# A change to a kernel

A Trainium2 kernel in raw Bass. Each change is traced through the code before it is run; then its result is given, and at the end why.

## The inputs

From the reference program:

~~~python
kernel_name = 'mk_seq_preln_d2_jaxref_r8_71c4a5'
~~~

The reference program's inputs, by name, type and shape:

~~~text
L0_attn_hidden_states: float32 [4, 512, 256]
L0_attn_W_in: float32 [4384, 256]
L0_attn_conv_w: float32 [2304, 4]
L0_attn_conv_b: float32 [2304]
L0_attn_dt_bias: float32 [32]
L0_attn_A_log: float32 [32]
L0_attn_D_param: float32 [32]
L0_attn_norm_w: float32 [2048]
L0_attn_W_out: float32 [256, 2048]
L0_ffn_w1: float32 [704, 256]
L0_ffn_w2: float32 [704, 256]
L0_ffn_w3: float32 [256, 704]
L1_attn_W_qkv: float32 [256, 768]
L1_attn_W_o: float32 [256, 256]
L1_ffn_gate_w: float32 [64, 256]
L1_ffn_e_bias: float32 [64]
L1_ffn_w1: float32 [64, 128, 256]
L1_ffn_w2: float32 [64, 256, 128]
L1_ffn_shared_up_w: float32 [512, 256]
L1_ffn_shared_down_w: float32 [256, 512]
~~~

## The kernel

This version passes the check below. Parts that the changes do not touch are left out, as marked.

~~~python
from contextlib import ExitStack
import numpy as np
import concourse.bass as bass
from concourse import mybir
ALU = mybir.AluOpType
ACT = mybir.ActivationFunctionType
AX = mybir.AxisListType
F32 = mybir.dt.float32
F16 = mybir.dt.float16
BF16 = mybir.dt.bfloat16
U32 = mybir.dt.uint32
P = 128
B, L, D = 4, 512, 256
T = L // P
KD = D // P
NTOK = B * L
# ... lines 17 to 24 left out
GF = INTER // G
GK = GF // P
UNITS = T * G
FF = 704
FT = (FF + P - 1) // P
AH, AD = 16, 16
MROWS, BROWS = 3, 12
QPARTS, KPARTS = (0, 0, 1, 1, 0, 2), (0, 1, 0, 1, 2, 0)
# ... lines 33 to 39 stand in the diff
EG = E // NG
SCALE = 2.5
SH = 512
ST = SH // P
XW = D + E + 1
PAIRS = E // 2
SETS = 3
SUMS = 2 * SETS
BLOCKS = 2 * B
BLOCK_T = NTOK // P // BLOCKS
# ... lines 50 to 54 left out
class Signal:
    def __init__(self, sem, step, per_row, start):
        self.sem, self.step, self.per_row, self.start = sem, step, per_row, start
        self.total = 0
    def inc(self, instruction):
        self.total += 1
        instruction.then_inc(self.sem, self.step)
# ... lines 62 to 64 left out
    def upto(self, k, b=0):
        value = (self.start + k + b * self.per_row) * self.step
        assert value > 0
        return value
    def last(self):
        return self.total * self.step
# ... lines 71 to 86 left out
def build(nc, a, per_row):
    with ExitStack() as ctx:
# ... lines 89 to 91 left out
        def signal(name, step=1, start=0):
            s = Signal(ctx.enter_context(nc.semaphore(name)), step, per_row.get(name, 0), start)
            signals[name] = s
            return s
        pb = [ctx.enter_context(nc.psum_tensor(f"bank{i}", [P, 512], F32)) for i in range(8)]
        xslot = nc.dram_tensor("xslot", (1 + E * CAP + T * TOPK * P, XW), F32).ap()
        acc = nc.dram_tensor("acc", (SUMS * (NTOK + CAP), D), F32).ap()
# ... lines 99 to 102 left out
        wout = sb("wout", [P, INTER // P, D])
        small = {}
        for group, fields in (("consts", CONSTS), ("params", PARAMS)):
            whole = small[group] = sb(group, [P, sum(fields.values())])
            first = 0
            for name, width in fields.items():
                small[name] = whole[:, first:first + width]
                first += width
# ... lines 111 to 115 left out
        before = small["before"]
# ... lines 117 to 128 left out
        xb = sb("xb", [P, T, D])
        xn = sb("xn", [P, T, D])
# ... lines 131 to 142 left out
        def carve(buf, at, n, dt=F32):
# ... lines 144 to 177 left out
        pob = sb("pob", [P, T, D])
# ... lines 179 to 184 left out
        qks = carve(pool_a, 0, AH * L, BF16).rearrange("p (h s n) -> p h s n", s=2, h=AH)
        qs, ks = qks[:, :, 0], qks[:, :, 1]
        parts = [carve(pool_b, i * 1536, 1536, BF16).rearrange("p (s n) -> p s n", s=6) for i in range(2)]
        rest = [carve(pool_b, 3072 + i * L, L) for i in range(2)]
        vt = carve(pool_b, 4096, T * AH * AV).rearrange("p (t h n) -> p t h n", t=T, h=AH)
        pT = [carve(pool_c, at, 512) for at in (0, 512, 1024, 3840, 4352, 4864, 5376, 6144)]
        oT = [carve(pool_c, 3584 + i * P, P) for i in range(2)]
        yat = carve(pool_c, 1536, T * D).rearrange("p (t n) -> p t n", t=T)
        yT = carve(pool_c, 2560, KD * L).rearrange("p (k n) -> p k n", k=KD)
        wq = carve(pool_c, 6144, KD * D).rearrange("p (k n) -> p k n", k=KD)
        wk = carve(pool_c, 6656, KD * D).rearrange("p (k n) -> p k n", k=KD)
        wv = carve(pool_c, 7168, KD * D).rearrange("p (k n) -> p k n", k=KD)
        wo = carve(pool_c, 7680, KD * D).rearrange("p (k n) -> p k n", k=KD)
        nmax = sb("nmax", [P, T * AH])
        mrest = sb("mrest", [P, AQ])
        mparts = [sb(f"mparts{i}", [P, AQ, MROWS], BF16) for i in range(2)]
        rsums = sb("rsums", [P, AQ])
        wsel = xrow[:, :, D:D + E]
# ... lines 203 to 208 left out
        sd = carve(pool_b, 7168, ST * D).rearrange("p (k n) -> p k n", k=ST)
        slots = sb("slots", [P, T, 8], U32)
        WB = 8
        W1, W2 = 2 * KD * P, 2 * D
# ... lines 213 to 222 left out
        load_group = [g for g, n in enumerate(loads_of) for _ in range(n)]
# ... lines 224 to 230 left out
        ys = [carve(pool_b, 3616 + i * D, D) for i in range(WB)]
        target = [sb(f"target{i}", [P, 1], U32) for i in range(WB)]
        in_pool_c = pool_c.shape[1] // (BLOCK_T * D)
        part_sum = [[carve(pool_c, n * BLOCK_T * D, BLOCK_T * D) if n < in_pool_c
                     else joint[:, (n - in_pool_c) * BLOCK_T * D:(n - in_pool_c + 1) * BLOCK_T * D]
# ... lines 236 to 252 left out
        ln_stats, ln_rstd, ln_xn, ln_T, ln_done = (signal(n) for n in ("ln_stats", "ln_rstd", "ln_xn", "ln_T", "ln_done"))
# ... lines 254 to 259 left out
        L_ready, M_ready = signal("L_ready"), signal("M_ready")
        rows_stored = signal("rows_stored", 16)
        dA_loaded, dec_loaded = ([signal(f"{n}{i}", 16) for i in range(2)] for n in ("dA_loaded", "dec_loaded"))
        xde_ready, sx_ready, btok_ready = (signal(n) for n in ("xde_ready", "sx_ready", "btok_ready"))
        yd_mm, yo_mm, ds_mm, yd_read, yo_read, S_ready = (signal(n) for n in ("yd_mm", "yo_mm", "ds_mm", "yd_read", "yo_read", "S_ready"))
        y_sum = signal("y_sum")
        g_ready, g_sq, ssq_mm, ssq_read, out_mm, po_read = (signal(n) for n in ("g_ready", "g_sq", "ssq_mm", "ssq_read", "out_mm", "po_read"))
        ms_mm, ms_ready, rms_rstd = signal("ms_mm"), signal("ms_ready"), signal("rms_rstd")
# ... lines 268 to 274 stand in the diff
        lg_mm, sc_ready, su_mm, sr_ready, hs_ready, sd_mm = (signal(n) for n in ("lg_mm", "sc_ready", "su_mm", "sr_ready", "hs_ready", "sd_mm"))
        sel_ready, w_ready, pos_mm, slots_ready, out_ready, cum_ready = (
            signal(n) for n in ("sel_ready", "w_ready", "pos_mm", "slots_ready", "out_ready", "cum_ready"))
        scattered, cleared = signal("scattered", 16), signal("cleared", 16)
        wm_loaded = [signal(f"wm_loaded{i}", 16) for i in range(len(loads_of))]
        xd_loaded = [signal(f"xd_loaded{i}", 16) for i in range(WB)]
        xdT_mm, xdT_ready, h_mm, hT_mm, hr_ready, hq_ready, y_mm, ys_ready, target_ready = (
            signal(n, start=1) for n in ("xdT_mm", "xdT_ready", "h_mm", "hT_mm", "hr_ready", "hq_ready", "y_mm", "ys_ready", "target_ready"))
# ... lines 283 to 290 left out
            eng.sem_inc(settled.sem, 1)
        attention_steps = []
        VALUES_BEHIND = 2
        of_group = [[n for n, u in enumerate(AUNITS) if u[0] == g] for g in range(len(AGROUPS))]
        for g in range(len(AGROUPS) + 2):
            ahead = of_group[g] if g < len(AGROUPS) else []
            behind = of_group[g - 2] if g >= 2 else []
            turns = max(len(ahead), len(behind))
# ... lines 299 to 305 stand in the diff
        for g in range(len(AGROUPS)):
            last = of_group[g][-1] + VALUES_BEHIND
            i = attention_steps.index(("exp", last)) + 1 if last < len(AUNITS) else len(attention_steps)
# ... lines 309 to 315 stand in the diff
        attention_steps.insert(attention_steps.index(("turn", 13)) + 1, ("normalize", 0))
        for i, n in ((9, 2), (5, 1), (0, 0)):
            attention_steps.insert(i, ("next", n))
        last_steps = [step for step in attention_steps if step != ("normalize", 0)]
        last_steps.insert(last_steps.index(("project", 0)) + 1, ("normalize", 0))
        last_steps.insert(last_steps.index(("turn", 13)) + 1, ("apply", 0))
        last_steps.insert(last_steps.index(("turn", 14)), ("turn norm", 0))
        of_pair_done = [max(g for g, (t, _) in enumerate(AGROUPS) if t // 2 == p) + 1 for p in range(2)]
        FIRST, LAST = -G, UNITS
        def ahead_of(s):
            g, r = s // T + 1, s % T
            if g >= G:
                return [], [], [], []
            x, z, turn = ([(kind, g, j) for j in range(GK)] for kind in "xzT")
            return [([], [x[0]], [x[1]], []), ([turn[0]], [x[2]], [z[0]], [turn[1]]),
                    ([turn[2]], [x[3]], [z[1]], []), ([turn[3]], [z[2]], [z[3]], [])][r]
        tile_b, tile_c, tile_tb = ("x", -1, 0), ("x", -1, 1), ("T", -1, 0)
# ... lines 333 to 340 left out
        def bank_of(tile):
            n = ring.index(tile)
# ... lines 343 to 362 left out
        def pair_count(b, n, p):
            return 2 * place(b, n) + p + 1
        def turned_bank(b, n, p_):
            return pb[3] if (b, n, p_) == (B - 1, 3, 1) else pb[p_]
        def logit_bank(b, p_):
            return pb[2 if p_ is None else 1 + p_]
        def position_bank(b, p_):
            return pb[5 if p_ is None else 1 + p_]
# ... lines 371 to 374 left out
        def tiles_of(p_):
            return (0, T) if p_ is None else (2 * p_, 2 * p_ + 2)
        def nth_half(p_):
            return 1 if p_ is None else p_ + 1
# ... lines 379 to 386 left out
        def load_sums(eng, g, copies):
            for q in copies:
                r0 = q * (NTOK + CAP) + g * BLOCK_T * P
                sums_loaded[g].inc(eng.dma_start(part_sum[g][q], acc[r0:r0 + BLOCK_T * P, :].rearrange("(p t) d -> p (t d)", t=BLOCK_T)))
        row_loads = [(wq, a["wq"]), (wk, a["wk"]), (wv, a["wv"]), (wo, a["wo"]), (pool_a[0:BROWS, :], a["rows"]),
# ... lines 392 to 399 left out
        def _(sp):
# ... lines 401 to 417 left out
            def load_tokens(n):
                for h in range(2):
                    r0 = 1 + (h * PAIRS + n) * CAP
                    xd_loaded[n % WB].inc(sp.dma_start(xd[n % WB][h * CAP:(h + 1) * CAP, :], xslot[r0:r0 + CAP, :]))
# ... lines 422 to 432 left out
            def load_dA(b, u):
# ... lines 434 to 436 left out
                elif b > 0 and u == 0:
                    sp.wait_ge(sT_mm.sem, sT_mm.upto(len(AUNITS), b - 1))
                elif b > 0:
# ... lines 440 to 442 left out
                for half in range(2):
                    h = g * GH + half * 4
                    dA_loaded[u % 2].inc(sp.dma_start(dA[u % 2][half], dA_rows[c:c + 1, h:h + 4, :].rearrange("o h k -> o (h k)").to_broadcast([P, 4 * P])))
            def load_dec(b, u):
# ... lines 447 to 449 left out
                elif b > 0:
# ... lines 451 to 457 left out
            def clear(i, n):
                for dst, width, rows_ in ((xslot[1:1 + E * CAP, :], XW, E * CAP), (acc[NTOK:, :], D, SUMS * (NTOK + CAP) - NTOK)):
                    lo, hi = (rows_ // P * k // n * P for k in (i, i + 1))
# ... lines 461 to 464 left out
            for b in range(B):
                store_rows(b)
                for u in range(UNITS):
# ... lines 468 to 472 left out
                    elif u == T:
# ... lines 474 to 476 left out
                    sp.wait_ge(gate_mm.sem, gate_mm.upto(INTER // P, b))
                    load_weights(0)
                sp.wait_ge(ln_xn.sem, ln_xn.upto(tile_count(b, 1, T - 1)))
                for dst, src in row_loads:
                    late_loaded.inc(sp.dma_start(dst, src))
                if b + 1 < B:
                    sp.wait_ge(ln_T.sem, ln_T.upto(pair_count(b, 1, 1)))
# ... lines 484 to 493 stand in the diff
            sp.wait_ge(v_mm.sem, v_mm.upto(T, b))
            load_weights(1)
            sp.wait_ge(pv_mm.sem, pv_mm.upto(len(AGROUPS), b))
            sp.wait_ge(wo_mm.sem, wo_mm.upto(2, b))
            load_weights(2)
            sp.wait_ge(slots_ready.sem, slots_ready.upto(2, b))
            load_weights(3)
            sp.wait_ge(sd_mm.sem, sd_mm.upto(1, b))
            sp.wait_ge(scattered.sem, scattered.upto(T * TOPK * B))
# ... lines 503 to 518 left out
        def _(act):
# ... lines 520 to 523 left out
            def at(s, k):
                act.wait_ge(s.sem, s.upto(k, b))
# ... lines 526 to 528 left out
            def warm(func):
                warmed.append(func)
                sa.activation(warm_out[0:1, len(warmed) - 1:len(warmed)], eps[0:1, 0:1], func)
            warmed = []
            def norm_copy(n, p_):
                dst = {1: h_hi, 3: routers[b].xnT}.get(n, xnT)
                act.wait_ge(ln_T.sem, ln_T.upto(pair_count(b, n, p_)))
                ln_done.inc(sa.activation(dst[:, :, p_ * 2 * P:(p_ + 1) * 2 * P], turned_bank(b, n, p_)[:, :].rearrange("p (k n) -> p k n", k=KD), ACT.Copy))
            def step_logs():
                at(dt_abs, 1)
                dt_log.inc(sa.activation(l_dt[:, :, :], u_dt[:, :, :], ACT.Exp, scale=-1.0))
                at(dt_log, 1)
                dt_log.inc(sa.activation(l_dt[:, :, :], l_dt[:, :, :], ACT.Ln, bias=1.0))
            def step_decays():
                at(a_ready, 1)
                dec_ready.inc(sa.activation(X[:, :, 0, :], a_[:, :, :], ACT.Exp))
                at(dec_mm, 1)
                dec_ready.inc(sa.activation(X[:, :, 1, :], pb[5][:, 2 * P:2 * P + T * H].rearrange("p (t h) -> p t h", t=T), ACT.Exp))
                dec_ready.inc(sa.activation(dec[:, :], pb[5][:, 2 * P + T * H:2 * P + 2 * T * H], ACT.Exp))
# ... lines 548 to 560 left out
            def silu(tile):
                _, g, j = tile
                i = nth(*tile)
                at(conv_done, i + 1)
                if i >= 4:
                    at(xT_mm, nth("T", g, j) - 1)
                dst = (BT[:, :], CTm[:, :])[i] if i < 2 else xsf[i % 2]
                silu_done.inc(sa.activation(dst, conv[i % 2], ACT.Silu))
            def skip_term(tile):
                _, g, j = tile
                i = nth(*tile)
                at(silu_done, i + 1)
                if g >= 2:
                    at(yd_read, T * (g - 1))
                xD_ready.inc(sa.activation(xD[g % 2][:, :, j * P:(j + 1) * P], xsf[i % 2].rearrange("p (c n) -> p c n", c=T),
                                           ACT.Copy, scale=dcol[:, g * GK + j:g * GK + j + 1]))
# ... lines 577 to 582 left out
            def turned(tile):
# ... lines 584 to 588 left out
                elif g == 1 and b > 0:
# ... lines 590 to 604 left out
            def read_squares(p_):
                at(ssq_mm, T * (G - 1) + 2 * p_ + 2)
                cols = slice(p_ * 2 * P, (p_ + 1) * 2 * P)
                ssq_read.inc(sa.activation(ssqT[:, cols], pb[5][:, cols], ACT.Copy))
            def mixer_steps():
                for s in range(LAST + 1):
                    first, early, late, last = ahead_of(s)
                    if s >= 1:
                        squares(s - 1)
                    if s == LAST - 1:
                        read_squares(0)
                    for tile in first:
                        turned(tile)
# ... lines 618 to 629 stand in the diff
            def ffn():
                warm(ACT.Sigmoid)
                for p_ in range(2):
                    norm_copy(1, p_)
                for f in range(FT):
                    at(up_mm, 2 * f + 1)
                    if f >= 2:
                        at(hid_done, f - 1)
# ... lines 638 to 640 left out
            def qkv():
                for p_ in range(2):
                    norm_copy(2, p_)
                for m in range(5):
                    if m < 4:
                        at(qk_mm, m + 1)
                        part1.inc(sa.activation(parts[m // 2][:, m % 2 * 3, :], pb[2 + m][:, :], ACT.Copy, scale=1.0 if m % 2 else AD ** -0.5))
                    if m >= 1:
                        at(qk_rest, m)
                        part2.inc(sa.activation(parts[(m - 1) // 2][:, (m - 1) % 2 * 3 + 1, :], rest[(m - 1) % 2], ACT.Copy))
                for q in range(2):
# ... lines 652 to 658 stand in the diff
            def attention(coming):
                here = b
                for step, n in attention_steps if coming is not None else last_steps:
                    if step == "next":
                        if coming is not None and n != 1:
                            row(coming)
                            if n == 0:
                                step_logs()
# ... lines 667 to 673 stand in the diff
                        oT_done.inc(sa.activation(oT[n % 2], pb[4 + n % 2][:, 0:P], ACT.Copy))
                    elif step == "rows":
                        t, q = AGROUPS[n]
                        at(mT_mm, n + 1)
                        mrow_done.inc(sa.activation(qs[0:MROWS, q * AQ:(q + 1) * AQ, t * P:(t + 1) * P],
                                                    pb[7][0:MROWS, :].rearrange("p (h k) -> p h k", h=AQ), ACT.Copy))
                    elif step == "turn outputs":
                        turn_outputs(n)
                    elif step == "turn norm":
                        norm_copy(3, n)
                    elif step == "exp":
# ... lines 685 to 688 left out
                        exp_done.inc(sa.activation(pT[n % len(pT)][:, 0:nh * (t + 1) * P], pb[(2, 3, 6)[n % 3]][:, 0:nh * (t + 1) * P], ACT.Exp))
# ... lines 690 to 711 left out
            def between(done, coming):
                def r(part, *args):
                    if done is not None:
                        row(done)
                        part(*args)
                def m(part, *args):
                    if coming is not None:
                        row(coming)
                        part(*args)
                def convolved(j):
                    silu(("x", 0, j))
                    skip_term(("x", 0, j))
# ... lines 724 to 728 left out
                m(silu, tile_b)
                m(tap, ("x", 0, 0))
                r(norm_copy, 3, 1)
                m(silu, tile_c)
# ... lines 733 to 756 left out
            pro_act.inc(sa.activation(expA[:, :], expA[:, :], ACT.Exp))
# ... lines 758 to 767 left out
            for r in range(B):
                coming = r + 1 if r + 1 < B else None
                row(r)
                mixer_steps()
                ffn()
                qkv()
                if coming is not None:
                    row(coming)
# ... lines 776 to 781 stand in the diff
                else:
                    finish()
            def square(i):
                act.wait_ge(hT_mm.sem, hT_mm.upto(i + 1))
                act.wait_ge(y_mm.sem, y_mm.upto(max(i - 1, 0)))
                hq_ready.inc(sa.activation(hq[i % 2], pb[6 + i % 2][:, 0:P], ACT.Square))
            square(0)
            for i in range(PAIRS):
# ... lines 790 to 795 left out
                for h in range(2):
                    rows = slice(h * CAP, (h + 1) * CAP)
                    e = h * PAIRS + i
                    ins = sa.activation(y[rows, :], pb[4 + i % 2][rows, 0:D], ACT.Copy, scale=xd[i % WB][rows, D + e:D + e + 1])
# ... lines 800 to 805 left out
        def _(pe):
            mm = nc.tensor.matmul
            def transpose(out, in_, size=P):
                return nc.tensor.transpose(out, in_, ident[0:size, 0:size])
# ... lines 810 to 812 left out
            def at(s, k):
                pe.wait_ge(s.sem, s.upto(k, b))
# ... lines 815 to 817 left out
            def norm_T(n, p_):
# ... lines 819 to 822 left out
                ln_T.inc(last)
            def normed(n):
                pe.wait_ge(ln_done.sem, ln_done.upto(pair_count(b, n, 1)))
# ... lines 826 to 831 left out
            def step_sums():
                at(a_ready, 1)
                for s, m in enumerate((upto_, ones)):
# ... lines 835 to 853 left out
            def take_bank(tile):
                n = ring.index(tile)
# ... lines 856 to 871 left out
            def turn_in(tile):
                _, g, j = tile
                bank = take_bank(tile)
                i = 0 if g < 0 else nth("x", g, j)
                at(silu_done, i + 1)
                src = BT[:, :] if g < 0 else xsf[i % 2]
                for t in range(T):
                    last = transpose(bank[:, t * P:(t + 1) * P], src[:, t * P:(t + 1) * P])
                xT_mm.inc(last)
# ... lines 881 to 902 left out
            def out_part(w):
                c, g = w % T, w // T
                at(g_ready, w + 1)
                for j in range(GK):
                    last = mm(pb[6 + c // 2][:, (c % 2) * D:(c % 2 + 1) * D], gs[w % 2][:, j * P:(j + 1) * P], wout[:, g * GK + j, :],
# ... lines 908 to 922 left out
                    mm(bank[:, :], identb[:, :], unread, start=True, stop=True)
            def mean_squares(p_):
                at(ssq_read, p_ + 1)
                for i in range(2):
                    t = 2 * p_ + i
                    last = mm(pb[p_][:, i:i + 1], ssqT[:, t * P:(t + 1) * P], selcol[:, :], start=True, stop=True)
                ms_mm.inc(last)
# ... lines 930 to 941 stand in the diff
                        out_part(s - 1)
                        sum_squares(s - 1)
                    if s < UNITS and s % T < T - 1:
                        to_state(s)
                    for tile in late:
                        project_in(tile)
                    for tile in last_:
                        turn_in(tile)
# ... lines 950 to 952 left out
            def ffn():
# ... lines 954 to 957 left out
                for f in range(FT + 2):
                    if f < FT:
                        for side, w in enumerate((w1q, w2q)):
                            if f >= 2:
                                at(hid_done, f - 1)
                            for k in range(KD):
                                for part in (h_hi, h_lo):
                                    last = mm(pb[2 + 2 * side + f % 2][:, :], w[:, k, f * P:(f + 1) * P], part[:, k, :],
                                              start=(k == 0 and part is h_hi), stop=(k == KD - 1 and part is h_lo))
                            up_mm.inc(last)
                    if f >= 2:
                        at(hh_done, f - 1)
                        at(hl_done, f - 1)
                        for t in range(T):
                            for part in (hh, hl):
                                last = mm(pb[down_bank[t]][:, 0:D], part[:, f - 2, t * P:(t + 1) * P], w3q[:, f - 2, :],
                                          start=(f == 2 and part is hh), stop=(f == FT + 1 and part is hl))
                            if f == FT + 1:
                                down_mm.inc(last)
            def qkv():
                for p_ in range(2):
                    norm_T(2, p_)
                normed(2)
                at(late_loaded, len(row_loads))
                for m in range(4):
                    half, w = m // 2, (wq, wk)[m % 2]
                    for k in range(KD):
                        last = mm(pb[2 + m][:, :], w[:, k, half * P:(half + 1) * P], xnT[:, k, :], start=(k == 0), stop=(k == KD - 1))
                    qk_mm.inc(last)
                for t in range(T):
                    for k in range(KD):
                        last = mm(pb[6 + t // 2][:, (t % 2) * D:(t % 2 + 1) * D], xnT[:, k, t * P:(t + 1) * P], wv[:, k, :],
                                  start=(k == 0), stop=(k == KD - 1))
                    v_mm.inc(last)
# ... lines 992 to 1001 stand in the diff
                    out = pb[n % 2][:, i * w:(i + 1) * w]
                    mm(out, qs[0:ROWS, h0 + i, t * P:(t + 1) * P], ks[0:ROWS, h0 + i, 0:w], start=True, stop=False)
                    last = mm(out[:, t * P:w], identb[:, :], maskb[:, :], start=False, stop=True)
                s_mm.inc(last)
            def maxima_rows(g):
                at(mp_done, g + 1)
                if g == 0:
# ... lines 1009 to 1011 left out
                for i in range(AQ):
# ... lines 1013 to 1028 left out
            def weighted_values(g):
                t, q = AGROUPS[g]
# ... lines 1031 to 1036 left out
                for kb in range(t + 1):
                    for h, (n, i) in enumerate(heads):
                        last = mm(pb[4 + g % 2][h * AV:(h + 1) * AV, 0:P], vt[:, kb, q * AQ + h, :],
                                  pT[n % len(pT)][:, (i * (t + 1) + kb) * P:(i * (t + 1) + kb + 1) * P], start=(kb == 0), stop=(kb == t))
                pv_mm.inc(last)
            def turn_outputs(p_):
                at(o_done, of_pair_done[p_])
                at(mrow_done, len(AGROUPS))
# ... lines 1045 to 1048 left out
            def project_out(p_):
                at(yT_done, p_ + 1)
                for i in range(2):
                    t = 2 * p_ + i
                    for k in range(KD):
                        last = mm(pb[t][:, 0:D], yT[:, k, t * P:(t + 1) * P], wo[:, k, :], start=(k == 0), stop=(k == KD - 1))
                wo_mm.inc(last)
            def turn(g):
                at(oT_done, g + 1)
                o_mm.inc(transpose(pb[4 + g % 2][:, P:2 * P], oT[g % 2]))
            def attention(coming):
# ... lines 1060 to 1062 left out
                for step, n in attention_steps if coming is not None else last_steps:
                    if step == "max":
                        scores(n)
                    elif step == "rows":
                        maxima_rows(n)
                    elif step == "exp":
                        transposed_scores(n)
                    elif step == "values":
                        weighted_values(n)
                    elif step == "turn":
                        turn(n)
                    elif step == "turn outputs":
                        turn_outputs(n)
                    elif step == "project":
                        project_out(n)
                    elif step == "turn norm":
                        norm_T(3, n)
                    elif step == "next" and n == 2 and coming is not None:
# ... lines 1081 to 1083 left out
            def router_logits(p_=None):
                lo, hi = tiles_of(p_)
                pe.wait_ge(ln_done.sem, ln_done.upto(pair_count(b, 3, hi // 2 - 1)))
# ... lines 1087 to 1099 left out
            def shared_down(p_):
                if p_ == 0:
                    at(hs_ready, ST)
                for t in range(2 * p_, 2 * p_ + 2):
                    for f in range(ST):
                        last = mm(sum_bank(b, p_)[:, (t % 2) * D:(t % 2 + 1) * D], hs[:, f, t * P:(t + 1) * P], sd[:, f, :],
# ... lines 1106 to 1129 left out
            def between(done, coming):
                def r(part, *args):
                    if done is not None:
                        row(done)
                        part(*args)
                def m(part, *args):
                    if coming is not None:
# ... lines 1137 to 1149 left out
                m(turn_in, tile_tb)
                r(shared_up, 0)
                r(shared_up, 1)
                m(turn_in, ("T", 0, 0))
# ... lines 1154 to 1158 left out
                m(turn_in, ("T", 0, 1))
                r(shared_down, 0)
                m(turn_in, ("T", 0, 2))
# ... lines 1162 to 1165 left out
                m(turn_in, ("T", 0, 3))
# ... lines 1167 to 1175 left out
                pe.wait_ge(s.sem, 16)
            step_products()
            step_sums()
            between(None, 0)
            for r in range(B):
                coming = r + 1 if r + 1 < B else None
                row(r)
                mixer_steps()
# ... lines 1184 to 1189 stand in the diff
                    normed(0)
                    step_products()
                    row(r)
                attention(coming)
                if coming is not None:
                    between(r, coming)
                else:
                    finish()
# ... lines 1198 to 1222 left out
            for i in range(PAIRS):
# ... lines 1224 to 1231 left out
                for e in range(2):
                    last = mm(pb[4 + i % 2][e * CAP:(e + 1) * CAP, 0:D], hq[i % 2][:, e * CAP:(e + 1) * CAP], w2m[i][:, e, :],
# ... lines 1234 to 1236 left out
        def _(dve):
# ... lines 1238 to 1241 left out
            def at(s, k):
                dve.wait_ge(s.sem, s.upto(k, b))
# ... lines 1244 to 1249 left out
            def norm(n, make=None):
                for t in range(T + 1):
                    if t < T:
                        if make is not None:
# ... lines 1254 to 1261 left out
            def norm_apply(n, t):
                dve.wait_ge(ln_rstd.sem, ln_rstd.upto(tile_count(b, n, t)))
                ln_xn.inc(v.tensor_scalar(norm_out(n)[:, t, 0:D], norm_in(n)[:, t, :], mv[:, t, 0:1], rstd[:, t:t + 1], ALU.subtract, ALU.mult))
# ... lines 1265 to 1289 left out
            def decays(u, half):
                if u == 0:
                    at(ident_mm, 1)
                if half == 0:
# ... lines 1294 to 1297 left out
                L_ready.inc(v.tensor_tensor_scan(Lx[:, half * 4:half * 4 + 4, :].rearrange("p h i -> p (h i)"), dA[u % 2][half],
# ... lines 1299 to 1331 left out
            def add_mixer(p_):
                at(rms_rstd, p_ + 1)
                at(out_mm, T * (G - 1) + 2 * p_ + 2)
                for t in range(2 * p_, 2 * p_ + 2):
                    po_read.inc(v.scalar_tensor_tensor(out=xb[:, t, :], in0=pb[6 + p_][:, (t % 2) * D:(t % 2 + 1) * D], scalar=rms[:, t:t + 1],
# ... lines 1337 to 1340 left out
            def mixer_steps():
                for s in range(LAST):
                    _, early, late, _ = ahead_of(s)
# ... lines 1344 to 1349 left out
                    for tile in early:
# ... lines 1351 to 1354 left out
                    for tile in late:
# ... lines 1356 to 1363 left out
            def ffn():
                for p_ in range(2):
                    dve.wait_ge(ln_done.sem, ln_done.upto(pair_count(b, 1, p_)))
                    cols = slice(p_ * 2 * P, (p_ + 1) * 2 * P)
# ... lines 1368 to 1377 left out
            def add_ffn(t):
                at(down_mm, t + 1)
                link(v.tensor_tensor(xb[:, t, :], pb[down_bank[t]][:, 0:D], xb[:, t, :], ALU.add))
            def qkv():
                at(late_loaded, len(row_loads))
                for m in range(5):
                    if m < 4:
                        at(part1, m + 1)
                        if m >= 2:
                            at(part3, m - 1)
                        qk_rest.inc(v.scalar_tensor_tensor(out=rest[m % 2], in0=pb[2 + m][:, :], scalar=1.0 if m % 2 else AD ** -0.5,
                                                           in1=parts[m // 2][:, m % 2 * 3, :], op0=ALU.mult, op1=ALU.subtract))
                    if m >= 1:
                        at(part2, m)
                        i = (m - 1) % 2 * 3
                        part3.inc(v.tensor_tensor(parts[(m - 1) // 2][:, i + 2, :], rest[(m - 1) % 2], parts[(m - 1) // 2][:, i + 1, :],
                                                  ALU.subtract))
            def values_norm(g):
                t, q = AGROUPS[g]
                at(o_mm, g + 1)
                sums = pb[4 + g % 2][:, P:2 * P].rearrange("p (h w) -> p h w", h=AQ)
                if g >= 1:
                    at(o_done, g)
                link(v.reciprocal(rsums[:, :], sums[:, :, AD]))
                o_done.inc(v.tensor_tensor(yat[:, t, q * AQ * AD:(q + 1) * AQ * AD].rearrange("p (h w) -> p h w", h=AQ),
                                           sums[:, :, 0:AD], heads(rsums[:, :], AQ, AD), ALU.mult))
            def add_attention(p_):
                if p_ == 0:
                    if b == 0:
                        wait_cleared(dve)
                    else:
                        dve.wait_ge(scattered.sem, scattered.upto(T * TOPK, b - 1))
                at(wo_mm, p_ + 1)
                for t in range(2 * p_, 2 * p_ + 2):
                    link(v.tensor_tensor(xb[:, t, :], pb[t][:, 0:D], xb[:, t, :], ALU.add))
                    norm_stats(3, t)
            def attention(coming):
                here = b
                for step, n in attention_steps if coming is not None else last_steps:
                    if step == "max":
# ... lines 1418 to 1421 left out
                        max_done.inc(v.tensor_reduce(nmax[:, t * AH + h0:t * AH + h0 + nh], src, AX.X, ALU.max, negate=True))
                    elif step == "turn":
                        values_norm(n)
                    elif step == "normalize":
                        add_attention(0)
                    elif step == "apply":
                        norm_apply(3, 0)
                        norm_apply(3, 1)
                    elif step == "next" and n < 2 and coming is not None:
# ... lines 1431 to 1467 left out
            def best_experts(p_=None):
                lo, hi = tiles_of(p_)
                r = routers[b]
                eoh = r.eoh[:, 0:(hi - lo) * E * TOPK].rearrange("p (t e k) -> p t e k", e=E, k=TOPK)
# ... lines 1472 to 1480 left out
                link(v.tensor_tensor(eoh, iota64[:, :].unsqueeze(1).unsqueeze(3).to_broadcast([P, hi - lo, E, TOPK]),
                                     r.eif[:, lo:hi, 0:TOPK].unsqueeze(2).to_broadcast([P, hi - lo, E, TOPK]), ALU.is_equal))
# ... lines 1483 to 1541 left out
            def between(done, coming):
                def r(part, *args):
                    if done is not None:
                        row(done)
                        part(*args)
                def m(part, *args):
                    if coming is not None:
# ... lines 1549 to 1587 left out
            pro_dve.inc(v.tensor_scalar(thr, pb[7][:, 0:3], 1.0 / (FF * D), 1e-8, ALU.mult, ALU.add))
# ... lines 1589 to 1598 left out
                last = v.scalar_tensor_tensor(out=wt[i], in0=wf[i], scalar=thr[:, i:i + 1], in1=low[i], op0=ALU.is_gt, op1=ALU.subtract)
            pro_dve.inc(last)
            step_sizes()
            step_exponents()
            between(None, 0)
            for r in range(B):
                coming = r + 1 if r + 1 < B else None
                row(r)
# ... lines 1607 to 1618 stand in the diff
                else:
                    finish()
            def take_tokens(i):
                dve.wait_ge(xdT_mm.sem, xdT_mm.upto(i + 1))
                dve.wait_ge(h_mm.sem, h_mm.upto(max(i - 1, 0)))
                xdT_ready.inc(v.tensor_copy(xdT[i % 2].rearrange("p k s -> p (k s)"), pb[i % 2][:, 0:KD * P]))
            def relu(i):
                dve.wait_ge(h_mm.sem, h_mm.upto(i + 1))
# ... lines 1627 to 1654 left out
        def _(pool):
            p = nc.gpsimd
            b = 0
            def at(s, k):
                pool.wait_ge(s.sem, s.upto(k, b))
# ... lines 1660 to 1683 left out
            def chunk_products(u, half):
                c, hs_ = u % T, slice(half * 4, half * 4 + 4)
                at(L_ready, 2 * u + half + 1)
# ... lines 1687 to 1693 left out
            def mixer_steps(done):
# ... lines 1695 to 1697 left out
                for s in range(-1, UNITS):
# ... lines 1699 to 1709 left out
                        at(yd_mm, u - 1)
                        at(xde_ready, grown(u - 1))
                    chunk_products(u, 0)
                    add_halves(s)
                    chunk_products(u, 1)
                    if c < T - 1:
                        at(xdt_ready, GK * (g + 1))
                        if u >= 2:
# ... lines 1718 to 1733 stand in the diff
                    at(ms_ready, p_ + 1)
                    settle(pool)
                    rms_rstd.inc(p.tensor_tensor(rms[:, 2 * p_:2 * p_ + 2], msv[:, 2 * p_:2 * p_ + 2], power[:, 2 * p_:2 * p_ + 2], ALU.pow))
                    norm_rstd(1, [2 * p_, 2 * p_ + 1])
            def maxima_parts(g):
                t, q = AGROUPS[g]
                m = nmax[:, t * AH + q * AQ:t * AH + (q + 1) * AQ]
                mp = mparts[g % 2]
# ... lines 1742 to 1754 left out
            pro_pool.inc(p.tensor_tensor(wout[:, :, :], wout[:, :, :], normw[:, :].unsqueeze(2).to_broadcast([P, INTER // P, D]), ALU.mult))
            for r in range(B):
# ... lines 1757 to 1761 left out
                v_ones.inc(p.memset(vt[:, :, :, AD:AV], 1.0))
                if coming is not None:
# ... lines 1764 to 1766 left out
                for g in range(len(AGROUPS)):
                    maxima_parts(g)
                    if g == 3 and coming is not None:
# ... lines 1770 to 1773 left out
            pool.wait_ge(scattered.sem, scattered.upto(T * TOPK, b - 1))
            for p_ in range(2):
                at(slots_ready, p_ + 1)
                at(w_ready, p_ + 1)
                for t in range(2 * p_, 2 * p_ + 2):
                    for k in range(TOPK):
# ... lines 1780 to 1790 left out
def constants():
    r = np.arange(P)
    upto = (r[:, None] <= r[None, :]).astype(np.float32)
    q, k = np.arange(L, dtype=np.float32), np.arange(L, dtype=np.float32)
    slopes = (2.0 ** (-8.0 / np.arange(1, AH + 1, dtype=np.float32))).astype(np.float32)
    def parts(v):
        out = []
        for _ in range(3):
            bits = np.ascontiguousarray(v).view(np.uint32)
            out.append(((bits + 0x7FFF + (bits >> 16 & 1)) & 0xFFFF0000).astype(np.uint32).view(np.float32))
            v = v - out[-1]
        return out
    qrows, krows = np.zeros((BROWS, AH, L), np.float32), np.ones((BROWS, AH, L), np.float32)
    for i, (at_q, slope) in enumerate(zip(parts(-slopes[:, None] * q[None, :]), parts(slopes))):
# ... lines 1805 to 1808 left out
    rows = (np.stack([qrows, krows], 2).reshape(BROWS, -1).view(np.uint32) >> 16).astype(np.uint16)
    mask = np.where(r[None, :] > r[:, None], -BIG, 0.0).astype(np.float32)
    rep = lambda v: np.ascontiguousarray(np.broadcast_to(np.asarray(v, np.float32), (P, len(v))))
    c = dict(ident=np.eye(P, dtype=np.float32), upto=upto, after=np.ascontiguousarray(1 - upto),
             before=(upto - np.eye(P, dtype=np.float32)), ones=np.ones((P, P), np.float32),
             rows=rows.view(np.float32),
             iota8=rep(np.arange(NG)), iota64=rep(np.arange(E)), slot0=rep(1 + CAP * np.arange(E)),
             eps=np.full((P, 1), EPS, np.float32),
             tokid=np.arange(NTOK, dtype=np.float32).reshape(-1, P).T.copy(),
             noslot=(1 + E * CAP + (r[:, None, None] + P * (TOPK * np.arange(T)[None, :, None] + np.arange(8)[None, None, :]))
                        ).reshape(P, -1).astype(np.float32),
             empty=(NTOK + r[:, None] % CAP).astype(np.float32),
             sum0=((r[:, None] // CAP + 2 * np.arange(2)[None, :]) * (NTOK + CAP)).astype(np.float32))
    return dict(rows=c["rows"], masks=np.concatenate([mask, mask.T], 1), consts=np.concatenate([c[n] for n in CONSTS], 1))
def layouts(i):
# ... lines 1824 to 1830 stand in the diff
        return out
    def rep(v):
        return np.ascontiguousarray(np.broadcast_to(v, (P, len(v))))
    flat = lambda w: np.ascontiguousarray(w.reshape(P, -1))
    wqkv = i["L1_attn_W_qkv"]
    out = dict(
        x=np.ascontiguousarray(i["L0_attn_hidden_states"]), win=tiles(i["L0_attn_W_in"].T),
        convw=np.ascontiguousarray(i["L0_attn_conv_w"].reshape(CT, P, TAPS).transpose(1, 0, 2)),
        convb=np.ascontiguousarray(i["L0_attn_conv_b"].reshape(CT, P).T),
        dtb=rep(i["L0_attn_dt_bias"]), alog=rep(i["L0_attn_A_log"]), dpar=rep(i["L0_attn_D_param"]),
        normw=np.ascontiguousarray(i["L0_attn_norm_w"].reshape(-1, P).T), wout=tiles(i["L0_attn_W_out"].T),
        w1=flat(tiles(padded(i["L0_ffn_w1"].T, D, FT * P))), w2=flat(tiles(padded(i["L0_ffn_w2"].T, D, FT * P))),
        w3=flat(tiles(padded(i["L0_ffn_w3"].T, FT * P, D))),
        wq=tiles(by_place(wqkv[:, 0:D])), wk=tiles(by_place(wqkv[:, D:2 * D])), wv=tiles(wqkv[:, 2 * D:]), wo=tiles(i["L1_attn_W_o"]),
        gw=tiles(i["L1_ffn_gate_w"].T), ebias=rep(i["L1_ffn_e_bias"]),
        su=tiles(i["L1_ffn_shared_up_w"].T), sd=tiles(i["L1_ffn_shared_down_w"].T),
        w1m=np.ascontiguousarray(i["L1_ffn_w1"].reshape(E, P, KD, P).transpose(0, 3, 2, 1)),
        w2m=np.ascontiguousarray(i["L1_ffn_w2"].transpose(0, 2, 1)))
    out["params"] = np.concatenate([out.pop(n).reshape(P, -1) for n in PARAMS], 1)
    return out
def kernel(**inputs):
    from concourse import bacc
    from concourse.bass_utils import run_bass_kernel_spmd
    arrays = {**layouts({k: np.asarray(v) for k, v in inputs.items()}), **constants()}
    def program(per_trip):
        nc = bacc.Bacc("TRN2", target_bir_lowering=False, num_devices=1)
        aps = {n: nc.dram_tensor(f"in_{n}", x.shape, F32, kind="ExternalInput").ap() for n, x in arrays.items()}
        aps["out"] = nc.dram_tensor("out", (B, L, D), F32, kind="ExternalOutput").ap()
# ... lines 1859 to 1864 left out
~~~

## The check

Each version is built for the chip and then run in the instruction-level simulator with its race detector on. The run must end, and the outputs must be finite and agree with the reference within bounds. A version can fail by a data race, a semaphore race, a deadlock, NaN or inf, wrong values, a read of memory that it has not written, or a refusal by the build. The simulator fills memory that was never written with NaN and refuses most reads of bytes that still belong to an earlier tile.

## Change 1, to the kernel above

~~~diff
--- before.py
+++ after.py
@@ -33,7 +33,7 @@
 ROWS = BROWS + len(QPARTS) * AD
 AV = 2 * AD
 AQ = 4
-AGROUPS = [(t, q) for half in range(2) for t in range(T) for q in range(half * 2, half * 2 + 2)]
+AGROUPS = [(t, q) for q in range(2) for t in range(T)] + [(t, q) for t in range(T) for q in (2, 3)]
 AUNITS = [(g, t, q * AQ + h, T // (t + 1) or 1) for g, (t, q) in enumerate(AGROUPS)
           for h in range(0, AQ, T // (t + 1) or 1)]
 E, TOPK, NG, TKG, CAP = 64, 6, 8, 4, 64
@@ -268,7 +268,7 @@
         up_mm, sig_done, hid_done, hh_done, hl_done, down_mm = (signal(n) for n in ("up_mm", "sig_done", "hid_done", "hh_done", "hl_done", "down_mm"))
         qk_mm, part1, part2, part3, qk_rest, v_mm, v_done, v_ones = (
             signal(n) for n in ("qk_mm", "part1", "part2", "part3", "qk_rest", "v_mm", "v_done", "v_ones"))
-        stacked = [signal(f"stacked{i}", 16) for i in range(2)]
+        stacked = [signal(f"stacked{i}", 16) for i in range(AQ)]
         s_mm, max_done, mp_done, mT_mm, mrow_done, sT_mm, exp_done, pv_mm, oT_done, o_mm, o_done = (
             signal(n) for n in ("s_mm", "max_done", "mp_done", "mT_mm", "mrow_done", "sT_mm", "exp_done", "pv_mm", "oT_done", "o_mm", "o_done"))
         yT_mm, yT_done, wo_mm = (signal(n) for n in ("yT_mm", "yT_done", "wo_mm"))
@@ -299,7 +299,7 @@
             for i in range(turns):
                 if i < len(ahead):
                     attention_steps.append(("max", ahead[i]))
-                if i == min(1, turns - 1) and 1 <= g <= len(AGROUPS):
+                if i == turns // 2 and 1 <= g <= len(AGROUPS):
                     attention_steps.append(("rows", g - 1))
                 if i < len(behind):
                     attention_steps.append(("exp", behind[i]))
@@ -309,7 +309,8 @@
             attention_steps.insert(i, ("values", g))
         for g in range(len(AGROUPS)):
             i = attention_steps.index(("values", g))
-            attention_steps.insert(min(i + 5, len(attention_steps)), ("turn", g))
+            attention_steps.insert(i + 1, ("copy", g))
+            attention_steps.insert(min(i + 6, len(attention_steps)), ("turn", g))
         i = attention_steps.index(("rows", len(AGROUPS) - 1))
         attention_steps.insert(i + 5, ("turn outputs", 0))
         attention_steps.insert(i + 8, ("project", 0))
@@ -484,10 +485,11 @@
                     xnext_loaded.inc(sp.dma_start(pob[:, :, :], rows_of(a["x"], b + 1)))
                 for half in range(2):
                     sp.wait_ge(part3.sem, part3.upto(2 * half + 2, b))
-                    for i, (qp, kp) in enumerate(zip(QPARTS, KPARTS)):
-                        r0, kp = BROWS + i * AD, kp + 3
-                        stacked[half].inc(sp.dma_start(qks[r0:r0 + AD, half * 8:half * 8 + 8],
-                                                       parts[half][:, qp:kp + 1:kp - qp, :]))
+                    for q in (2 * half, 2 * half + 1):
+                        rows_ = slice(q % 2 * (P // 2), (q % 2 + 1) * (P // 2))
+                        for i, (qp, kp) in enumerate(zip(QPARTS, KPARTS)):
+                            r0, kp = BROWS + i * AD, kp + 3
+                            stacked[q].inc(sp.dma_start(qks[r0:r0 + AD, q * AQ:(q + 1) * AQ], parts[half][rows_, qp:kp + 1:kp - qp, :]))
             b = B - 1
             sp.wait_ge(out_mm.sem, out_mm.upto(UNITS, b))
             sp.wait_ge(down_mm.sem, down_mm.upto(T, b))
@@ -618,12 +620,10 @@
                     for tile in early + late:
                         if tile[0] == "x":
                             tap(tile)
+                            silu(tile)
+                            skip_term(tile)
                         else:
                             gate(tile)
-                    for tile in early + late:
-                        if tile[0] == "x":
-                            silu(tile)
-                            skip_term(tile)
                     for tile in last:
                         turned(tile)
                 read_squares(1)
@@ -652,7 +652,6 @@
                     at(v_mm, 2 * q + 2)
                     v_done.inc(sa.activation(vt[:, 2 * q:2 * q + 2, :, 0:AD],
                                              pb[6 + q][:, :].rearrange("p (t h n) -> p t h n", t=2, h=AH), ACT.Copy))
-                warm(ACT.Exp)
             def turn_outputs(p_):
                 at(yT_mm, p_ + 1)
                 yT_done.inc(sa.activation(yT[:, :, p_ * 2 * P:(p_ + 1) * 2 * P], pb[7][:, :].rearrange("p (k n) -> p k n", k=KD), ACT.Copy))
@@ -667,7 +666,7 @@
                             else:
                                 step_decays()
                             row(here)
-                    elif step == "turn":
+                    elif step == "copy":
                         at(pv_mm, n + 1)
                         if n >= 2:
                             at(o_mm, n - 1)
@@ -776,6 +775,7 @@
                     for p_ in range(2):
                         norm_copy(0, p_)
                     row(r)
+                warm(ACT.Exp)
                 attention(coming)
                 if coming is not None:
                     between(r, coming)
@@ -930,12 +930,12 @@
             def mixer_steps():
                 for s in range(LAST + 1):
                     first, early, late, last_ = ahead_of(s)
-                    for tile in first:
-                        turn_in(tile)
                     if s < UNITS:
                         within(s)
                         if s % T:
                             from_state(s)
+                    for tile in first:
+                        turn_in(tile)
                     for tile in early:
                         project_in(tile)
                     if s >= 1:
@@ -992,10 +992,8 @@
             def scores(n):
                 g, t, h0, nh = AUNITS[n]
                 w = (t + 1) * P
-                if n == 0:
-                    at(stacked[0], len(QPARTS))
-                if g == 2 * T:
-                    at(stacked[1], len(QPARTS))
+                if AGROUPS[g] in ((0, 0), (0, 1), (0, 2), (0, 3)):
+                    at(stacked[AGROUPS[g][1]], len(QPARTS))
                 if n >= 2:
                     at(max_done, n - 1)
                 for i in range(nh):
@@ -1184,6 +1182,7 @@
                 ffn()
                 qkv()
                 if coming is not None:
+                    at(qk_rest, 4)
                     row(coming)
                     for p_ in range(2):
                         norm_T(0, p_)
@@ -1607,12 +1606,13 @@
                 mixer_steps()
                 ffn()
                 norm(2, add_ffn)
-                qkv()
                 if coming is not None:
+                    dve.wait_ge(ln_T.sem, ln_T.upto(pair_count(r, 2, 1)))
                     row(coming)
                     dve.wait_ge(xnext_loaded.sem, xnext_loaded.upto(coming + 1))
                     norm(0)
                     row(r)
+                qkv()
                 attention(coming)
                 if coming is not None:
                     between(r, coming)
@@ -1718,16 +1718,16 @@
                             at(ds_mm, grown(u - 1))
                         xde_ready.inc(p.tensor_tensor(by_head(xde[u % 2]), by_head(xdt[g % 2][:, c, :]),
                                                       Lx[:, :, P - 1:P].to_broadcast([P, GH, HP]), ALU.mult))
-                    if done is not None and 1 <= s <= T * TOPK // 2:
+                    if done is not None and 0 <= s < T * TOPK // 2:
                         row(done)
-                        if s == 1:
+                        if s == 0:
                             at(slots_ready, 1)
                             at(w_ready, 1)
                             if b == 0:
                                 wait_cleared(pool)
                             else:
                                 pool.wait_ge(scattered.sem, scattered.upto(T * TOPK, b - 1))
-                        for i in range(2 * s - 2, 2 * s):
+                        for i in range(2 * s, 2 * s + 2):
                             scatter(i // TOPK, i % TOPK)
                         row(here)
                 for p_ in range(2):
@@ -1824,7 +1824,7 @@
     def tiles(w):
         return np.ascontiguousarray(w.reshape(-1, P, w.shape[1]).transpose(1, 0, 2))
     def by_place(w):
-        return np.ascontiguousarray(w.reshape(D, 2, AH // 2, AD).transpose(0, 1, 3, 2)).reshape(D, D)
+        return np.ascontiguousarray(w.reshape(D, AQ, AH // AQ, AD).transpose(0, 1, 3, 2)).reshape(D, D)
     def padded(w, rows, cols):
         out = np.zeros((rows, cols), np.float32)
         out[:w.shape[0], :w.shape[1]] = w
~~~

### Trace

1. The diff, hunk by hunk.
 - `AGROUPS` becomes q0 with t0..3, q1 with t0..3, then (t, 2),(t, 3) interleaved. `AUNITS` follows.
 - `stacked` becomes four semaphores.
 - "rows" moves from `min(1, turns - 1)` to `turns // 2` in each block.
 - A "copy" step follows each "values"; "turn" is inserted at i + 6.
 - Stacking DMAs go per q, from 64 partitions of `parts[half]`.
 - ACT mixer: `silu`/`skip_term` directly after `tap`.
 - `warm(ACT.Exp)` moves to just before `attention`.
 - The ACT `oT` copy moves from "turn" to "copy".
 - PE mixer: `turn_in(first)` after `within`/`from_state`.
 - `scores` waits on `stacked[q]` at (0, q).
 - PE adds `at(qk_rest, 4)` before `norm_T(0, ...)`.
 - DVE `norm(0)` for the coming row goes before `qkv()`, behind a wait on `ln_T`.
 - Pool scatters run one step earlier.
 - `by_place` groups heads by four.

2. Head layout. `reshape(D, AQ, AH // AQ, AD).transpose(0, 1, 3, 2)` gives column q·64 + d·4 + h. Half 0 holds q 0,1, so q 1 sits on partitions 64..127, as `rows_` says. The source [64, 2, 512] in order (d, h) fills `qks[r0:r0+16, 4 heads]`, [16, 4, 2, 512], in the same order. The sizes agree: 64·2·512 = 16·4·2·512.

3. `stacked[q]` gets 6 increments of 16 per row, and `at(stacked[q], len(QPARTS))` asks for 6. Each (0, q) group is a single unit (nh = 4) and is the first group of its q: groups 0, 4, 8, 9. Later scores of that q follow on the same PE queue. This wait is sound.

4. Units: g0:0; g1:1-2; g2:3-6; g3:7-10; g4:11; g5:12-13; g6:14-17; g7:18-21; g8:22; g9:23; g10:24-25; g11:26-27; g12:28-31; g13:32-35; g14:36-39; g15:40-43. `of_pair_done` gives 12 and 16 in both versions, so `turn_outputs(0)` still needs `o_done` 12.

5. Does "copy" n ever precede "turn" n−2, on which ACT waits with `at(o_mm, n - 1)`? First trip: V0 C0 M9 R2 M10 M11 T0. Middle: V8 C8 M29 E25 V9 C9 M30 T8 R11 M31 T9. At most one "values" lies between V(g) and T(g), so T(n−2) is always earlier than C(n). The end is V14 C14 E42 E43 V15 C15 T14 T15, and C15 needs only T13. That suspicion ends here.

6. The tail of the list, by hand. Block g = 16 has no ahead and behind 36-39, so turns = 4 and "rows" 15 comes at i = 2: E36 E37 R15 E38 E39. Block 17: E40 E41 E42 E43. V13 follows E37 (35 + 2), V14 follows E41, V15 goes at the end. Before the copies the tail is: E36 E37 V13 R15 E38 E39 E40 E41 V14 E42 E43 V15.

7. For g = 13, C13 goes at i + 1 and T13 at i + 6: V13 C13 R15 E38 E39 E40 T13 E41 V14 C14 E42 E43 V15 C15 T14 T15. With r the index of R15, `insert(i + 5, ("turn outputs", 0))` puts it directly after T13. `insert(i + 8, ("project", 0))` then lands after V14: R15 E38 E39 E40 T13 TO0 E41 V14 P0 C14.

8. In the earlier code "rows" came at i = 1: E36 R15 E37 V13 E38 E39 TO0 E40 E41 P0 T13 V14. There project 0 stood before turn 13. The change has reversed these two, and two later insertions are anchored to them.

9. Rows 0 to 2 use `attention_steps`, where "normalize" goes at index(("turn", 13)) + 1: T13 NORM TO0 E41 V14 P0. DVE waits early in `add_attention(0)` at `at(wo_mm, p_ + 1)`. Does PE need DVE before P0? `turn_outputs(0)` needs `o_done` 12, produced at T11, and `mrow_done` 16, produced by ACT from R15 with all maxima already taken. E41 has its maxima. V14's leading waits are left out; V14 reuses bank 4, whose previous reader `values_norm(12)` ran at T12. The printed lines show no cycle here.

10. The last row has `coming` None and uses `last_steps`. Normalize is removed and reinserted by `last_steps.index(("project", 0)) + 1`. Then `last_steps.insert(last_steps.index(("turn", 13)) + 1, ("apply", 0))`. Result: T13 APPLY TO0 E41 V14 P0 NORM C14 ... "turn norm" T14 T15. On DVE "apply" now comes before "normalize".

11. What does "apply" need? `norm_apply(3, 0)` runs `dve.wait_ge(ln_rstd.sem, ln_rstd.upto(tile_count(b, n, t)))` for norm 3 of row 3, tile 0. The statistics behind that rstd are `norm_stats(3, t)`, called in `add_attention(0)` after `xb` receives the attention output. `add_attention(0)` is the "normalize" step, later in DVE's own stream. DVE cannot reach it, because it stands at the `ln_rstd` wait.

12. Could another increment meet the wait? The count is cumulative over tiles, with a distinct place for norm 3. Norm 3 of row 3 has no statistics until `add_attention(0)`, and there is no coming row whose norm 0 could add tiles. Pool's rstd routine is left out, but it cannot properly serve a tile whose statistics DVE has not issued. In the earlier order (P0 NORM T13 APPLY) DVE issued the statistics first. So DVE stops for ever; ACT and PE stop behind it at steps needing `o_done` 15 and 16 or norm 3's turned tiles.

13. The other places, briefly. DVE's early `norm(0)` waits for `ln_T` of norm 2 pair 1, so the PE has read `xn` before it is overwritten; its input `pob` is guarded by `xnext_loaded`. Pool's steps around that rstd are left out. PE's `norm_T(0)` writes banks 0 and 1 after `normed(2)`, so ACT has copied norm 2 out; `norm_copy(0)` rewrites `xnT` only after `ln_T`, which follows the q, k and v matmuls. PE completes matmuls in program order, as the Trainium skill's TensorE page states.

14. ACT's `silu` directly after `tap` keeps its `conv_done` and `xT_mm` waits. The scatters still cover 24 per row (s = 0..11, two each) with the slot and weight waits at s = 0. The removed `warm` is only relocated. No certain race appears in the printed lines.

15. Ranking: the circular order on DVE in the last row is certain on every schedule, since it lies in one engine's in-order stream. No earlier fault is established in rows 0 to 2. The forecast is that the run stops in row 3's attention, with DVE waiting on `ln_rstd` for statistics that it would itself issue later.

Verdict before the run: it deadlocks (chance of passing: 4 in 100).

### Result

The version deadlocked.

~~~text
DeadlockException: Deadlock detected!
simulate(): machine quiescent with 29 timeline(s) still parked — deadlock:
  core 0 I-10757: parked on SemWait { wait: SyncWait { sync_type: semaphore, id: 118, ant_name: Some("ln_xn"), wait_mode: sem_ge_imm, wait_value: Some(61), wait_reg: None }, receive_overhead_ns: 29 }
  core 0 I-14932: parked on SemWait { wait: SyncWait { sync_type: semaphore, id: 117, ant_name: Some("ln_rstd"), wait_mode: sem_ge_imm, wait_value: Some(61), wait_reg: None }, receive_overhead_ns: 7 }
  core 0 I-17866: parked on SemWait { wait: SyncWait { sync_type: semaphore, id: 116, ant_name: Some("ln_stats"), wait_mode: sem_ge_imm, wait_value: Some(61), wait_reg: None }, receive_overhead_ns: 8 }
[cut]
~~~

## Trying a fix

Steps 10 to 12 found this fault: the three printed waits, on `ln_xn`, `ln_rstd` and `ln_stats`, all want 61, norm 3's first tile in row 3; the message is cut there. A repair must place "apply" behind "normalize", so its anchor changes; rows 0 to 2 have no "apply".

~~~diff
--- before.py
+++ after.py
@@ -320,5 +320,5 @@
         last_steps = [step for step in attention_steps if step != ("normalize", 0)]
         last_steps.insert(last_steps.index(("project", 0)) + 1, ("normalize", 0))
-        last_steps.insert(last_steps.index(("turn", 13)) + 1, ("apply", 0))
+        last_steps.insert(last_steps.index(("normalize", 0)) + 1, ("apply", 0))
         last_steps.insert(last_steps.index(("turn", 14)), ("turn norm", 0))
         of_pair_done = [max(g for g, (t, _) in enumerate(AGROUPS) if t // 2 == p) + 1 for p in range(2)]
~~~

The last row becomes T13 TO0 E41 V14 P0 NORM APPLY C14, with "turn norm" still before T14. DVE issues both tiles' statistics before it waits for their rstd, and P0 needs no later DVE step. No count or buffer changes. The remaining risk is a fault that the stop hid in the last row's tail, such as a bank or buffer reused without a wait; the printed waits show none. Chance of passing: 88 in 100.

The patched version passed the check.

The pass bears out the cause in the simulator; the patched version was not run on a chip. Reading 61 as norm 3's first tile rests on the left-out `tile_count`. The patch cures the order and keeps every hunk, none of which was tested alone. It leaves no DVE step between "normalize" and "apply", where turn 13 once stood. By the printed order, placing "apply" just before "turn norm" should also mend it.

## Why change 1 failed

Each engine follows its step list in order, as the code's loops over `last_steps` show, so a step that waits must follow any step of its own stream that feeds it, directly or, as here, through another engine. The kernel before the change ran project 0, normalize, turn 13, apply, so the two anchors agreed by position alone. The Trainium skill gives VectorE a strict FIFO queue, so a chip would hang too (not run).

The trace in hindsight. Steps 7, 8, 10 and 11 decided it; the orders and the counts 12 and 16 recount correctly.

Step 8, "two later insertions are anchored to them": three are, since `attention_steps` also anchors "normalize" to turn 13.

Step 12, "ACT and PE stop behind it at steps needing `o_done` 15 and 16 or norm 3's turned tiles": ACT meets the second alternative, and PE meets neither. "turn norm" stands before turn 14, so PE meets norm 3 first, waiting for the normalized tiles (the printed wait on `ln_xn`; the body of `norm_T` is left out), and ACT's `norm_copy(3, 0)` waits for PE's turned tiles. The step's "distinct place" for norm 3 rested on left-out code.

Steps 9 and 13 leaned on left-out waits, Pool code and norm inputs. The patched version's pass settles for the simulator that normalize before project 0 in rows 0 to 2 and the early `norm(0)` hold.

To carry over. When a change moves steps of a schedule built by index-anchored inserts, rebuild every derived list by hand and check, per engine, that each step that waits still follows every step of the same stream that feeds it, directly or through another engine.
